# A change to a kernel

A Trainium2 kernel in raw Bass. Each change is traced through the code before it is run; then its result is given, and at the end why.

## The kernel

This version passes the check below. Parts that the changes do not touch are left out, as marked.

~~~python
from contextlib import ExitStack
import concourse.bass as bass
from concourse import mybir
F32 = mybir.dt.float32
I32 = mybir.dt.int32
U32 = mybir.dt.uint32
ALU = mybir.AluOpType
ACT = mybir.ActivationFunctionType
AX_X = mybir.AxisListType.X
P = 128
BIG = 1e30
LN_EPS = 1e-5
SOFTMAX_EPS = 1e-16
# ... lines 14 to 26 stand in the diff
    N, D = x.shape
    E = src.shape[0]
    H, C = att_src.shape
    NX = router_w.shape[0]
    TILES = -(-N // P)
    FULL = N // P
    LAST = N - FULL * P
    EC = E // CHUNKS
    BLK = P - 3
    KB = EC // BLK
    NB = E // BLK
    NW = TILES * WIN_PER_TILE
# ... lines 39 to 47 stand in the diff
            return ctx.enter_context(nc.sbuf_tensor(name, shape, dt))
        def sem(name):
# ... lines 50 to 70 stand in the diff
        work = sb("work", [P, 5 * SC])
        edges_i = work[0:2 * CHUNKS, 0:EC].bitcast(I32)
        edges_f = work[0:2 * CHUNKS, SC:SC + EC]
        att_bc = work[:, 2 * SC:2 * SC + 2 * H * C].rearrange("p (a n) -> p a n", a=2)
        att_junk = work[:, 2 * SC + 2 * H * C:2 * SC + 2 * H * C + C]
        ids_i = work[:, 4 * SC:4 * SC + NW * WINDOW // 2].bitcast(I32)
        buf_E = work[:, 0:EC]
        buf_keep = work[:, SC:SC + EC + 1]
        buf_reset = work[:, 2 * SC:2 * SC + EC + 1]
        buf_F = work[:, 3 * SC:3 * SC + EC]
        buf_B = work[:, 4 * SC:4 * SC + EC]
# ... lines 82 to 97 stand in the diff
        half = sb("half", [P, TILES])
        inv_tmp = sb("inv_tmp", [P, TILES])
# ... lines 100 to 121 stand in the diff
            sem("in_x"), sem("in_edges"), sem("in_att"), sem("in_W"), sem("in_weights"), sem("in_small"), sem("in_scan"))
        in_win = sem("in_win")
# ... lines 124 to 129 stand in the diff
        va_ready = sem("va_ready")
        xn_ready, xnT_done, xnT_ready, score_done, score_copied = (
            sem("xn_ready"), sem("xnT_done"), sem("xnT_ready"), sem("score_done"), sem("score_copied"))
        xn_stored = [sem(f"xn_stored{j}") for j in range(UNROLL)]
# ... lines 134 to 148 stand in the diff
        proj_done, tn_ready, tr_done, tT_ready = sem("proj_done"), sem("tn_ready"), sem("tr_done"), sem("tT_ready")
        logit_done, shift_ready, exp_ready = sem("logit_done"), sem("shift_ready"), sem("exp_ready")
        comb_ready, combT_done, combT_ready, b2_done = (
            sem("comb_ready"), sem("combT_done"), sem("combT_ready"), sem("b2_done"))
        hT_done, h_ready, y_done, y_free = sem("hT_done"), sem("h_ready"), sem("y_done"), sem("y_free")
        out_stored = [sem(f"out_stored{j}") for j in range(2)]
# ... lines 155 to 157 left out
        def _(sp):
            sp.dma_start(edges_i[0:CHUNKS, :], src.rearrange("(c j) -> c j", c=CHUNKS)).then_inc(in_edges, 16)
            sp.dma_start(edges_i[CHUNKS:, :], scan_dst).then_inc(in_edges, 16)
            sp.wait_ge(x_pad, 1)
            sp.dma_start(x_all[:, 0:FULL, :], x[0:FULL * P, :].rearrange("(t p) d -> p t d", p=P)).then_inc(in_x, 16)
            sp.dma_start(x_all[0:LAST, FULL, :], x[FULL * P:N, :]).then_inc(in_x, 16)
            sp.dma_start(W_sb[:, :, :], W.rearrange("(k p) n -> p k n", p=P)).then_inc(in_W, 16)
            for a, att in enumerate((att_src, att_dst)):
                sp.dma_start(att_bc[:, a, :], att.rearrange("h c -> (h c)").partition_broadcast(P)).then_inc(in_att, 16)
# ... lines 167 to 169 left out
            sp.dma_start(bias_bc[:, :], gnn_bias.partition_broadcast(P)).then_inc(in_small, 16)
            sp.dma_start(b2_sb[:, :], b2).then_inc(in_small, 16)
# ... lines 172 to 176 left out
            sp.wait_ge(scan_pad, 2)
            for h in range(H):
                r = h * CHUNKS
                sp.dma_start(dst_scan_i[r:r + CHUNKS, 1:EC + 1], scan_dst).then_inc(in_scan, 16)
                sp.dma_start(dst_scan_i[r + 1:r + CHUNKS, 0:1], scan_dst[0:CHUNKS - 1, EC - 1:EC],
# ... lines 182 to 206 stand in the diff
                             agg_table[bass.ds(n * 2 + j, 1), :, :].rearrange("t p n -> (t p) n")).then_inc(agg_in[j], 16)
            def store_out(j, n):
                sp.wait_ge(y_free, (n * 2 + (j + 1)) * NX + 2)
                sp.dma_start(out[bass.ds((n * 2 + j) * P, P), :], res[j][:, :]).then_inc(out_stored[j], 16)
            load_agg(0, 0)
            load_agg(1, 0)
            with sp.Fori(0, TILES // 2 - 1) as i:
                for j in range(2):
                    sp.wait_ge(proj_done, i * 2 + (j + 1))
# ... lines 216 to 218 left out
            last = TILES // 2
            sp.wait_ge(proj_done, TILES - 2)
# ... lines 221 to 223 left out
            sp.wait_ge(y_free, TILES * NX + 2)
            sp.dma_start(out[FULL * P:N, :], res[0][0:LAST, :]).then_inc(out_stored[0], 16)
            sp.wait_ge(out_stored[0], 16 * (last + 1))
            sp.wait_ge(out_stored[1], 16 * last)
        @block.gpsimd
        def _(pool):
            count = [0]
            def link(ins):
                count[0] += 1
                ins.then_inc(pool_chain, 1)
                pool.wait_ge(pool_chain, count[0])
            pool.memset(x_all[:, FULL, :], 0.0).then_inc(x_pad, 1)
            link(pool.memset(ident[:, :], 0.0))
            pool.affine_select(out=ident[:, :], in_=ident[:, :], compare_op=ALU.not_equal, fill=1.0, base=0,
# ... lines 238 to 243 stand in the diff
                link(pool.tensor_copy(node_ids[:, n * HALF_IDS:(n + 1) * HALF_IDS], ids_i[:, 0:HALF_IDS]))
# ... lines 245 to 282 stand in the diff
            pe.wait_ge(edges_ready, 1)
            for k in range(KB):
                m = pe.transpose(bank[k // 16][0:BLK, (k % 16) * 32:(k % 16) * 32 + 32],
                                 edges_f[:, k * BLK:(k + 1) * BLK], ident[0:32, 0:32])
            m.then_inc(edgesT_done, 1)
            pe.wait_ge(va_ready, 1)
            with pe.Fori(0, TILES // UNROLL) as i:
                for j in range(UNROLL):
                    pe.wait_ge(xn_ready, i * UNROLL + (j + 1))
                    pe.wait_ge(score_copied, i * UNROLL)
                    pe.transpose(bank[2 + j][:, 0:P], xn[j][:, 0:P], ident[:, :])
                    pe.transpose(bank[2 + j][:, P:D], xn[j][:, P:D], ident[:, :]).then_inc(xnT_done, 1)
                for j in range(UNROLL):
                    pe.wait_ge(xnT_ready, i * UNROLL + (j + 1))
                    for k in range(2):
# ... lines 298 to 308 stand in the diff
                pe.transpose(bank[0][0:1, P:2 * P], cols[:, 1:2], ident[:, :]).then_inc(row_done, 1)
                pe.wait_ge(row_ready, n + 1)
                pe.transpose(bank[1][:, 0:1], chain_rows[0:1, 3 * P + 1 + n % 2:4 * P + 1 + n % 2],
                             ident[0:1, 0:1]).then_inc(col_done, 1)
            pe.wait_ge(alpha_scan, 1)
            for k in range(KB):
                if k >= UNROLL:
                    pe.wait_ge(alpha_ready, k - UNROLL + 1)
# ... lines 317 to 349 stand in the diff
                pe.wait_ge(agg_in[j], (n + 1) * 16)
                for k in range(2):
                    for h in range(H):
                        m = pe.matmul(bank[0][:, 0:C], aggt[j][:, k * H + h, :], W_sb[:, k, h * C:(h + 1) * C],
# ... lines 354 to 403 left out
        def _(act):
            with act.Fori(0, TILES // UNROLL) as i:
                for j in range(UNROLL):
                    act.wait_ge(xnT_done, i * UNROLL + (j + 1))
                    act.copy(xnT[j][:, :], bank[2 + j][:, 0:D]).then_inc(xnT_ready, 1)
                for j in range(UNROLL):
# ... lines 410 to 419 stand in the diff
            for k in range(KB):
                act.wait_ge(alphaT_done, k + 1)
                act.copy(alpha_v[:, k, :, :], bank[2 + k % UNROLL][0:BLK, 0:P].rearrange("p (h c) -> p h c", h=H))\
                    .then_inc(alpha_ready, 1)
            act.sem_inc(acc_free, ACC_RING)
# ... lines 425 to 431 stand in the diff
                tile_out(0, i)
                tile_out(1, i)
            tile_out(0, TILES // 2)
            act.wait_ge(in_small, 16 * 6)
            def route(j, t):
                act.wait_ge(tr_done, t + 1)
                act.copy(tT[j][:, :, :], bank[1][:, 0:D].rearrange("p (k n) -> p k n", k=2)).then_inc(tT_ready, 1)
                act.wait_ge(shift_ready, t + 1)
                act.activation(small[j][:, 8:8 + NX], bank[1][:, D:D + NX], ACT.Exp, bias=small[j][:, 0:1],
                               accum_out=small[j][:, 1:2]).then_inc(exp_ready, 1)
            def mix(t):
                act.wait_ge(combT_done, t + 1)
                act.copy(combT[:, :], bank[1][0:NX, 384:384 + P]).then_inc(combT_ready, 1)
            def gelus(e, t):
                act.wait_ge(hT_done, t * NX + (e + 1))
# ... lines 447 to 465 left out
        def _(dve):
            count = [0]
            def link(ins):
                count[0] += 1
                ins.then_inc(dve_chain, 1)
                dve.wait_ge(dve_chain, count[0])
            dve.memset(zeros[:, :], 0.0).then_inc(zero_ready, 1)
            def inv_sqrt(chained, y, var, t, half_v):
                chained(dve.tensor_scalar(half_v, var, LN_EPS, None, ALU.add))
                chained(dve.tensor_single_scalar(t.bitcast(I32), half_v.bitcast(I32), 1, op=ALU.arith_shift_right))
                chained(dve.tensor_scalar(y.bitcast(I32), t.bitcast(I32), -1.0, RSQRT_MAGIC, ALU.mult, ALU.add))
                chained(dve.tensor_scalar(half_v, half_v, -0.5, None, ALU.mult))
                for _ in range(NEWTON_STEPS):
# ... lines 479 to 484 stand in the diff
            dve.tensor_copy(edges_f, edges_i).then_inc(edges_ready, 1)
            dve.wait_ge(in_x, 32)
            with dve.Fori(0, TILES) as t:
                dve.bn_stats(stats[:, bass.ds(t, 1), :].rearrange("p t s -> p (t s)"),
                             x_all[:, bass.ds(t, 1), :].rearrange("p t d -> p (t d)")).then_inc(dve_chain, 1)
            count[0] += TILES
            dve.wait_ge(dve_chain, count[0])
# ... lines 492 to 501 left out
            for a in range(2):
                for k in range(2):
                    for h in range(H):
                        link(dve.tensor_tensor_reduce(out=att_junk, in0=W_sb[:, k, h * C:(h + 1) * C],
                                                      in1=att_bc[:, a, h * C:(h + 1) * C], scale=1.0, scalar=0.0,
                                                      op0=ALU.mult, op1=ALU.add,
                                                      accum_out=va[:, k, a * H + h:a * H + h + 1]))
            dve.sem_inc(va_ready, 1)
            with dve.Fori(0, TILES // UNROLL) as i:
                for j in range(UNROLL):
                    dve.wait_ge(xn_stored[j], i * 16)
                    dve.wait_ge(xnT_done, i * UNROLL)
                    dve.tensor_scalar(xn[j][:, :].unsqueeze(1), x_all[:, bass.ds(i * UNROLL + j, 1), :],
                                      mean[:, bass.ds(i * UNROLL + j, 1)], rstd[:, bass.ds(i * UNROLL + j, 1)],
                                      ALU.subtract, ALU.mult).then_inc(xn_ready, 1)
# ... lines 517 to 548 stand in the diff
                turn[0] += 1
                r = (lambda a: a[:, ::-1]) if back else (lambda a: a)
                end = res_v[:, 0:1] if back else res_v[:, EC - 1:EC]
                link(dve.tensor_tensor_scan(r(res_v), r(data0), r(data1), init, op0, op1))
# ... lines 553 to 571 left out
            dve.tensor_tensor(buf_E, buf_E, buf_F, ALU.subtract).then_inc(exp_in, 1)
            dve.wait_ge(exp_out, 1)
            chained_scan(buf_F, buf_keep[:, 0:EC], buf_E, cols[:, 2:3], ALU.mult, ALU.add, 0.0, False)
            chained_scan(buf_B, buf_keep[:, 1:EC + 1], buf_E, cols[:, 3:4], ALU.mult, ALU.add, 0.0, True)
            link(dve.tensor_tensor(buf_B, buf_B, buf_E, ALU.subtract))
            link(dve.scalar_tensor_tensor(buf_F, buf_F, SOFTMAX_EPS, buf_B, ALU.add, ALU.add))
# ... lines 578 to 601 stand in the diff
            per_tile = head_links + route_links + begin_links
            start = count[0]
            def linker(t, at):
                k = [at]
                def link_t(ins, nop_after=False):
                    k[0] += 1
                    ins.then_inc(dve_chain, 1)
                    dve.wait_ge(dve_chain, t * per_tile + (start + k[0]))
                    if nop_after:
                        dve.sem_inc(dve_mark, 1)
# ... lines 612 to 691 left out
~~~

## The check

Each version is built for the chip and then run in the instruction-level simulator with its race detector on. The run must end, and the outputs must be finite and agree with the reference within bounds. A version can fail by a data race, a semaphore race, a deadlock, NaN or inf, wrong values, a read of memory that it has not written, or a refusal by the build. The simulator fills memory that was never written with NaN and refuses most reads of bytes that still belong to an earlier tile.

## Change 1, to the kernel above

~~~diff
--- before.py
+++ after.py
@@ -14,13 +14,15 @@
 NEG_SLOPE = 0.2
 RSQRT_MAGIC = float(0x5F3759DF)
 NEWTON_STEPS = 4
+STAGE2_LINKS = 6
 INV_SQRT_LINKS = 4 + 3 * NEWTON_STEPS
 CHUNKS = 16
 WINDOW = 16
 WIN_PER_TILE = P // WINDOW
 G_RING = 16
-IDX_GROUP = 4
+HALF = 8
 A_RING = 8
+GROUP = 4
 ACC_RING = 4
 UNROLL = 5
 def gat_moe_kernel(nc, x, src, dst, W, att_src, att_dst, gnn_bias, router_w, w1, b1, w2, b2, out):
@@ -39,9 +41,9 @@
     assert EC * CHUNKS == E and KB * BLK == EC and H * CHUNKS == P and H * WINDOW == P
     assert D == 2 * P and C == D and NB % G_RING == 0 and TILES % UNROLL == 0 and KB % UNROLL == 0
     assert TILES % 2 == 1 and WIN_PER_TILE % ACC_RING == 0
-    xn_table = nc.dram_tensor("xn_table", [TILES * P, D], F32).ap()
-    score_src_table = nc.dram_tensor("score_src_table", [TILES * P, H], F32).ap()
-    score_dst_table = nc.dram_tensor("score_dst_table", [TILES * P, H], F32).ap()
+    ROW = D + H
+    node_table = nc.dram_tensor("node_table", [TILES * P, ROW], F32).ap()
+    edge_rows = nc.dram_tensor("edge_rows", [CHUNKS, KB, P, D], F32).ap()
     agg_table = nc.dram_tensor("agg_table", [TILES, P, 2 * H * P], F32).ap()
     with ExitStack() as ctx:
         def sb(name, shape, dt=F32):
@@ -50,21 +52,42 @@
             return ctx.enter_context(nc.semaphore(name))
         x_all = sb("x_all", [P, TILES, D])
         W_sb = sb("W_sb", [P, 2, H * C])
-        w1_sb = sb("w1_sb", [P, NX, 2, D])
-        w2_sb = sb("w2_sb", [P, NX, 2, D])
+        expert_w = sb("expert_w", [P, 2, NX * 2 * D])
+        w1_sb = expert_w[:, 0, :].rearrange("p (e k n) -> p e k n", e=NX, k=2)
+        w2_sb = expert_w[:, 1, :].rearrange("p (e k n) -> p e k n", e=NX, k=2)
+        lo_hot = expert_w[0:BLK, 0, 0:HALF * P].rearrange("p (c n) -> p c n", n=P)
+        lo_hotT = [expert_w[:, 0, (1 + j) * HALF * P:(1 + j) * HALF * P + HALF * BLK] for j in range(2)]
+        hi_picked = expert_w[0:BLK, 1, 0:HALF * TILES * H].rearrange("p (c n) -> p c n", c=HALF)
+        hi_hot = expert_w[0:BLK, 1, 2048:2048 + HALF * TILES].rearrange("p (c n) -> p c n", c=HALF)
+        win_junk = expert_w[:, 1, 3072:3072 + NB]
         alpha = sb("alpha", [BLK, NB, H])
         dst_f = sb("dst_f", [BLK, NB])
-        src_b = sb("src_b", [BLK, NB], I32)
-        idx_k = sb("idx_k", [BLK, KB, 2 * CHUNKS], I32)
+        dst_rel = sb("dst_rel", [BLK, NB])
+        src_k = sb("src_k", [P, KB, CHUNKS], I32)
+        dst_k = sb("dst_k", [BLK, KB + 1, CHUNKS], I32)
+        dst_lo = sb("dst_lo", [BLK, KB + 1, CHUNKS])
+        dst_hi = sb("dst_hi", [BLK, KB + 1, CHUNKS])
         node_ids = sb("node_ids", [P, NW * WINDOW])
         ident = sb("ident", [P, P])
         win_end = sb("win_end", [1, NB + 1], I32)
+        win_f = sb("win_f", [1, NB + 1])
+        extra_f = sb("extra_f", [1, NB])
+        reach = sb("reach", [1, NB], I32)
+        extra_sum = sb("extra_sum", [1, NB + 1])
+        extra_before = sb("extra_before", [1, NB + 1], I32)
+        far_f = sb("far_f", [1, NB // GROUP])
+        far = sb("far", [1, NB // GROUP], I32)
+        win_cols = sb("win_cols", [P, 4])
+        win_blocks = sb("win_blocks", [1, 2 * P], I32)
+        ones_row = sb("ones_row", [1, P])
         bias_bc = sb("bias_bc", [P, D])
         router_sb = sb("router_sb", [P, 2, NX])
         b1_sb = sb("b1_sb", [P, NX, 2])
         b2_sb = sb("b2_sb", [NX, D])
         va = sb("va", [P, 2, 2 * H])
         expert_ids = sb("expert_ids", [P, NX])
+        win_ids = sb("win_ids", [P, 1])
+        win_ids_i = sb("win_ids_i", [P, 1], I32)
         expert_ids_i = sb("expert_ids_i", [P, NX], I32)
         zeros = sb("zeros", [P, D])
         SC = EC + 2
@@ -82,16 +105,24 @@
         dst_scan_f = work[:, 3 * SC:3 * SC + EC + 2]
         dst_scan_i = work[:, 4 * SC:4 * SC + EC + 2].bitcast(I32)
         o = 0
-        rows = work[0:BLK, o:o + G_RING * D].rearrange("p (s d) -> p s d", s=G_RING)
+        rows = work[:, o:o + G_RING * D].rearrange("p (s d) -> p s d", s=G_RING)
+        got_rows = [work[:, 3 * SC + j * HALF * ROW:3 * SC + (j + 1) * HALF * ROW].rearrange("p (s d) -> p s d", s=HALF)
+                    for j in range(2)]
         o += G_RING * D
-        spread = work[0:BLK, o:o + A_RING * P].rearrange("p (s n) -> p s n", s=A_RING)
-        o += A_RING * P
+        spread = work[0:BLK, o:o + A_RING * 2 * P].rearrange("p (s h d) -> p s h d", s=A_RING, h=H)
+        o += A_RING * 2 * P
+        extra = work[0:BLK, o:o + 2 * P].rearrange("p (s n) -> p s n", s=2)
+        o += 2 * P
         stage = [work[:, o + j * 2 * H * P:o + (j + 1) * 2 * H * P].rearrange("p (m n) -> p m n", n=P)
                  for j in range(2)]
         o += 4 * H * P
         aggt = [work[:, o + j * 2 * H * P:o + (j + 1) * 2 * H * P].rearrange("p (m n) -> p m n", n=P)
                 for j in range(2)]
-        assert o + 4 * H * P <= 5 * SC
+        o += 4 * H * P
+        tT = [work[:, o + j * D:o + (j + 1) * D].rearrange("p (k n) -> p k n", k=2) for j in range(2)]
+        o += 2 * D
+        h_sb = [work[:, o + j * D:o + (j + 1) * D].rearrange("p (k n) -> p k n", k=2) for j in range(2)]
+        assert o + 2 * D <= 5 * SC
         stats = sb("stats", [P, TILES, 6])
         mean = sb("mean", [P, TILES])
         rstd = sb("rstd", [P, TILES])
@@ -100,22 +131,19 @@
         xn = [sb(f"xn{j}", [P, D]) for j in range(UNROLL)]
         xnT = [sb(f"xnT{j}", [P, D]) for j in range(UNROLL)]
         score_all = sb("score_all", [P, TILES, 2 * H])
-        idx_stage = [sb(f"idx_stage{j}", [BLK, 2 * CHUNKS], I32) for j in range(UNROLL)]
-        got_src = [sb(f"got_src{j}", [BLK, CHUNKS, H]) for j in range(UNROLL)]
-        got_dst = [sb(f"got_dst{j}", [BLK, CHUNKS, H]) for j in range(UNROLL)]
-        edge_e = [sb(f"edge_e{j}", [BLK, P]) for j in range(UNROLL)]
+        idx_stage = [sb(f"idx_stage{j}", [P, HALF], I32) for j in range(2)]
+        edge_e = sb("edge_e", [BLK, P])
+        edge_z = sb("edge_z", [BLK, HALF, H])
+        score_d = [sb(f"score_d{j}", [BLK, HALF, H]) for j in range(2)]
         cols = sb("cols", [P, 8])
         chain_rows = sb("chain_rows", [1, 4 * P + 4])
-        idx_row = [sb(f"idx_row{j}", [BLK, IDX_GROUP], I32) for j in range(G_RING // IDX_GROUP)]
         y1 = [sb(f"y1_{j}", [P, D]) for j in range(2)]
         tn = [sb(f"tn{j}", [P, D]) for j in range(2)]
         res = [sb(f"res{j}", [P, D]) for j in range(2)]
         comb = [sb(f"comb{j}", [P, NX]) for j in range(2)]
         small = [sb(f"small{j}", [P, 80]) for j in range(2)]
         top_idx = [sb(f"top_idx{j}", [P, 8], U32) for j in range(2)]
-        tT = [sb(f"tT{j}", [P, 2, P]) for j in range(2)]
         combT = sb("combT", [NX, P])
-        h_sb = [sb(f"h_sb{j}", [P, 2, P]) for j in range(2)]
         banks = ctx.enter_context(nc.psum_tensor("banks", [P, 8, 512], F32))
         bank = [banks[:, j, :] for j in range(8)]
         in_x, in_edges, in_att, in_W, in_weights, in_small, in_scan = (
@@ -124,6 +152,7 @@
         dve_chain, pool_chain, act_chain = sem("dve_chain"), sem("pool_chain"), sem("act_chain")
         dve_mark, pool_mark = sem("dve_mark"), sem("pool_mark")
         consts_ready = sem("consts_ready")
+        scan_read = sem("scan_read")
         x_pad, zero_ready = sem("x_pad"), sem("zero_ready")
         edges_ready = sem("edges_ready")
         edgesT_done, idx_ready = sem("edgesT_done"), sem("idx_ready")
@@ -134,15 +163,22 @@
         tables_stored = sem("tables_stored")
         scan_pad = sem("scan_pad")
         idx_staged = sem("idx_staged")
-        got = [sem(f"got{j}") for j in range(UNROLL)]
+        got = [sem(f"got{j}") for j in range(2)]
+        rows_stored = [sem(f"rows_stored{j}") for j in range(2)]
+        got_used = [sem(f"got_used{j}") for j in range(2)]
+        lo_ready, loT_done, loT_ready = sem("lo_ready"), sem("loT_done"), sem("loT_ready")
+        hi_done, hi_read = sem("hi_done"), sem("hi_read")
         edge_ready, edgeT_done, edge_copied = sem("edge_ready"), sem("edgeT_done"), sem("edge_copied")
         col_ready, row_done, row_ready, col_done = sem("col_ready"), sem("row_done"), sem("row_ready"), sem("col_done")
         exp_in, exp_out = sem("exp_in"), sem("exp_out")
         alpha_scan, alphaT_done, alpha_ready = sem("alpha_scan"), sem("alphaT_done"), sem("alpha_ready")
+        win_row_ready, win_bc_done, win_cols_ready, win_row_done = (
+            sem("win_row_ready"), sem("win_bc_done"), sem("win_cols_ready"), sem("win_row_done"))
         win_ready = sem("win_ready")
-        rows_in = [sem(f"rows_in{j}") for j in range(G_RING)]
-        rows_free, spread_ready, spread_free = sem("rows_free"), sem("spread_ready"), sem("spread_free")
-        win_done, acc_free = sem("win_done"), sem("acc_free")
+        rows_in = [sem(f"rows_in{j}") for j in range(G_RING // GROUP)]
+        spread_ready, block_done = sem("spread_ready"), sem("block_done")
+        extra_ready, extra_free = sem("extra_ready"), sem("extra_free")
+        acc_free = sem("acc_free")
         stage_out = [sem(f"stage_out{j}") for j in range(2)]
         bias_added = sem("bias_added")
         agg_in = [sem(f"agg_in{j}") for j in range(2)]
@@ -182,25 +218,30 @@
                              allow_slow_non_contiguous=True).then_inc(in_scan, 16)
                 sp.dma_start(dst_scan_i[r:r + CHUNKS - 1, EC + 1:EC + 2], scan_dst[1:CHUNKS, 0:1],
                              allow_slow_non_contiguous=True).then_inc(in_scan, 16)
+            with sp.Fori(0, TILES // UNROLL) as i:
+                for j in range(UNROLL):
+                    sp.wait_ge(xn_ready, i * UNROLL + (j + 1))
+                    sp.dma_start(node_table[:, 0:D].rearrange("(t p) d -> t p d", p=P)[bass.ds(i * UNROLL + j, 1), :, :]
+                                 .rearrange("t p d -> (t p) d"), xn[j][:, :]).then_inc(xn_stored[j], 16)
+            sp.wait_ge(score_copied, TILES)
+            sp.dma_start(node_table[:, D:].rearrange("(t p) h -> p t h", p=P), score_all[:, :, 0:H]).then_inc(tables_stored, 16)
+            with sp.Fori(0, KB) as k:
+                for j in range(2):
+                    sp.wait_ge(got[j], k * (16 * HALF) + 16 * HALF)
+                    sp.dma_start(edge_rows.rearrange("c k p d -> k p c d")[bass.ds(k, 1), :, j * HALF:(j + 1) * HALF, :]
+                                 .rearrange("k p c d -> (k p) c d"), got_rows[j][:, :, 0:D]).then_inc(rows_stored[j], 16)
+            sp.wait_ge(alpha_ready, KB)
+            for j in range(2):
+                sp.wait_ge(rows_stored[j], 16 * KB)
             for e in range(NX):
                 sp.dma_start(w1_sb[:, e, :, :], w1[e].rearrange("(k p) n -> p k n", p=P)).then_inc(in_weights, 16)
                 sp.dma_start(w2_sb[:, e, :, :], w2[e].rearrange("(k p) n -> p k n", p=P)).then_inc(in_weights, 16)
-            with sp.Fori(0, TILES // UNROLL) as i:
-                for j in range(UNROLL):
-                    sp.wait_ge(xn_ready, i * UNROLL + (j + 1))
-                    sp.dma_start(xn_table.rearrange("(t p) d -> t p d", p=P)[bass.ds(i * UNROLL + j, 1), :, :]
-                                 .rearrange("t p d -> (t p) d"), xn[j][:, :]).then_inc(xn_stored[j], 16)
-            sp.wait_ge(score_copied, TILES)
-            sp.dma_start(score_src_table.rearrange("(t p) h -> p t h", p=P), score_all[:, :, 0:H]).then_inc(tables_stored, 16)
-            sp.dma_start(score_dst_table.rearrange("(t p) h -> p t h", p=P), score_all[:, :, H:]).then_inc(tables_stored, 16)
-            def store_stage(j, n):
-                sp.wait_ge(acc_free, (n * 2 + (j + 1)) * WIN_PER_TILE + ACC_RING)
-                sp.dma_start(agg_table[bass.ds(n * 2 + j, 1), :, :].rearrange("t p n -> (t p) n"),
-                             stage[j].rearrange("p m n -> p (m n)")).then_inc(stage_out[j], 16)
-            with sp.Fori(0, TILES // 2) as i:
-                store_stage(0, i)
-                store_stage(1, i)
-            store_stage(0, TILES // 2)
+            blocks = edge_rows.rearrange("c k p d -> p (c k) d")
+            with sp.Fori(0, NB // G_RING) as i:
+                for g in range(G_RING // GROUP):
+                    sp.wait_ge(block_done, i * G_RING + (g + 1) * GROUP)
+                    sp.dma_start(rows[:, g * GROUP:(g + 1) * GROUP, :],
+                                 blocks[:, bass.ds(i * G_RING + g * GROUP, GROUP), :]).then_inc(rows_in[g], 16)
             def load_agg(j, n):
                 sp.wait_ge(stage_out[j], (n + 1) * 16)
                 sp.dma_start(aggt[j].rearrange("p m n -> p (m n)"),
@@ -238,6 +279,8 @@
                                pattern=[[-1, P]], channel_multiplier=1).then_inc(consts_ready, 1)
             link(pool.iota(expert_ids_i[:, :], pattern=[[1, NX]], base=0, channel_multiplier=0))
             pool.tensor_copy(expert_ids[:, :], expert_ids_i[:, :]).then_inc(consts_ready, 1)
+            link(pool.iota(win_ids_i[:, :], pattern=[[0, 1]], base=0, channel_multiplier=1))
+            pool.tensor_copy(win_ids[:, :], win_ids_i[:, :]).then_inc(consts_ready, 1)
             HALF_IDS = NW * WINDOW // 2
             for n in range(2):
                 link(pool.iota(ids_i[:, 0:HALF_IDS], pattern=[[1, HALF_IDS]], base=n * HALF_IDS, channel_multiplier=0))
@@ -245,38 +288,33 @@
             pool.memset(dst_scan_i[:, 0:1], -1).then_inc(scan_pad, 1)
             pool.memset(dst_scan_i[:, EC + 1:EC + 2], -1).then_inc(scan_pad, 1)
             pool.wait_ge(idx_ready, 1)
-            pool.wait_ge(tables_stored, 32)
-            with pool.Fori(0, KB // UNROLL) as i:
-                for j in range(UNROLL):
-                    pool.wait_ge(edge_ready, i * UNROLL + j)
-                    pool.tensor_copy(idx_stage[j][:, :], idx_k[:, bass.ds(i * UNROLL + j, 1), :]).then_inc(idx_staged, 1)
-                    pool.wait_ge(idx_staged, i * UNROLL + (j + 1))
+            pool.wait_ge(tables_stored, 16)
+            for j in range(UNROLL):
+                pool.wait_ge(xn_stored[j], 16 * (TILES // UNROLL))
+            pool.wait_ge(scan_read, 1)
+            with pool.Fori(0, KB) as k:
+                for j in range(2):
+                    pool.wait_ge(rows_stored[j], k * 16)
+                    pool.wait_ge(got_used[j], k)
+                    pool.tensor_copy(idx_stage[j][:, :].unsqueeze(1), src_k[:, bass.ds(k, 1), j * HALF:(j + 1) * HALF])\
+                        .then_inc(idx_staged, 1)
+                    pool.wait_ge(idx_staged, k * 2 + (j + 1))
                     pool.sem_inc(pool_mark, 1)
-                    for c in range(CHUNKS):
-                        pool.indirect_dma_start(got_src[j][:, c, :], None, score_src_table,
+                    for c in range(HALF):
+                        pool.indirect_dma_start(got_rows[j][:, c, :], None, node_table,
                                                 bass.IndirectOffsetOnAxis(idx_stage[j][:, c:c + 1], 0)).then_inc(got[j], 16)
-                        pool.indirect_dma_start(got_dst[j][:, c, :], None, score_dst_table,
-                                                bass.IndirectOffsetOnAxis(idx_stage[j][:, CHUNKS + c:CHUNKS + c + 1], 0))\
-                            .then_inc(got[j], 16)
             pool.wait_ge(in_small, 16 * 6)
             with pool.Fori(0, TILES) as t:
                 pool.tensor_tensor(x_all[:, bass.ds(t, 1), :], x_all[:, bass.ds(t, 1), :], bias_bc[:, :].unsqueeze(1), ALU.add)\
                     .then_inc(bias_added, 1)
-            pool.wait_ge(alpha_ready, KB)
-            for j in range(UNROLL):
-                pool.wait_ge(xn_stored[j], 16 * (TILES // UNROLL))
-            with pool.Fori(0, NB // G_RING) as i:
-                for q in range(G_RING // IDX_GROUP):
-                    pool.wait_ge(rows_free, i * G_RING + (q * IDX_GROUP + IDX_GROUP - 1))
-                    pool.tensor_copy(idx_row[q][:, :], src_b[:, bass.ds(i * G_RING + q * IDX_GROUP, IDX_GROUP)])\
-                        .then_inc(idx_staged, 1)
-                    pool.wait_ge(idx_staged, i * (G_RING // IDX_GROUP) + (KB + q + 1))
-                    for k in range(IDX_GROUP):
-                        s = q * IDX_GROUP + k
-                        pool.wait_ge(rows_free, i * G_RING + (s + 1))
-                        pool.sem_inc(pool_mark, 1)
-                        pool.indirect_dma_start(rows[:, s, :], None, xn_table,
-                                                bass.IndirectOffsetOnAxis(idx_row[q][:, k:k + 1], 0)).then_inc(rows_in[s], 16)
+            def store_stage(j, n):
+                pool.wait_ge(acc_free, (n * 2 + (j + 1)) * WIN_PER_TILE + ACC_RING)
+                pool.dma_start(agg_table[bass.ds(n * 2 + j, 1), :, :].rearrange("t p n -> (t p) n"),
+                             stage[j].rearrange("p m n -> p (m n)")).then_inc(stage_out[j], 16)
+            with pool.Fori(0, TILES // 2) as i:
+                store_stage(0, i)
+                store_stage(1, i)
+            store_stage(0, TILES // 2)
         @block.tensor
         def _(pe):
             pe.wait_ge(consts_ready, 2)
@@ -298,11 +336,35 @@
                         m = pe.matmul(bank[2 + j][:, D:D + 2 * H], xnT[j][:, k * P:(k + 1) * P], va[:, k, :],
                                       start=(k == 0), stop=(k == 1))
                     m.then_inc(score_done, 1)
-            with pe.Fori(0, KB // UNROLL) as i:
-                for j in range(UNROLL):
-                    pe.wait_ge(edge_ready, i * UNROLL + (j + 1))
-                    pe.wait_ge(edge_copied, i * UNROLL)
-                    pe.transpose(bank[2 + j][:, 0:BLK], edge_e[j][:, :], ident[0:BLK, 0:BLK]).then_inc(edgeT_done, 1)
+            pe.wait_ge(win_row_ready, 1)
+            pe.matmul(bank[0][:, 0:NB], ones_row[0:1, :], win_f[0:1, 0:NB], start=True, stop=True).then_inc(win_bc_done, 1)
+            pe.wait_ge(win_cols_ready, 1)
+            for n in range(2):
+                m = pe.transpose(bank[1][0:1, n * P:(n + 1) * P], win_cols[:, n:n + 1], ident[:, :])
+            m.then_inc(win_row_done, 1)
+            pe.wait_ge(win_ready, 1)
+            pe.wait_ge(score_copied, TILES)
+            def turn_lo(j, n):
+                pe.wait_ge(lo_ready, n + 1)
+                pe.wait_ge(loT_ready, n)
+                for c in range(HALF):
+                    m = pe.transpose(bank[c // 4][:, (c % 4) * P:(c % 4) * P + BLK], lo_hot[:, c, :], ident[0:BLK, 0:BLK])
+                m.then_inc(loT_done, 1)
+            def pick_lo(j, n):
+                pe.wait_ge(loT_ready, n + 1)
+                pe.wait_ge(hi_read, n)
+                for c in range(HALF):
+                    m = pe.matmul(bank[2 + c // 2][0:BLK, (c % 2) * TILES * H:(c % 2 + 1) * TILES * H],
+                                  lo_hotT[j][:, c * BLK:(c + 1) * BLK], score_all[:, :, H:2 * H], start=True, stop=True)
+                m.then_inc(hi_done, 1)
+            turn_lo(0, 0)
+            with pe.Fori(0, KB) as k:
+                for j in range(2):
+                    turn_lo(1 - j, k * 2 + (j + 1))
+                    pick_lo(j, k * 2 + j)
+                pe.wait_ge(edge_ready, k + 1)
+                pe.wait_ge(edge_copied, k)
+                pe.transpose(bank[7][:, 0:BLK], edge_e[:, :], ident[0:BLK, 0:BLK]).then_inc(edgeT_done, 1)
             for n in range(4):
                 pe.wait_ge(col_ready, n + 1)
                 pe.transpose(bank[0][0:1, 0:P], cols[:, 0:1], ident[:, :])
@@ -317,33 +379,42 @@
                 pe.transpose(bank[2 + k % UNROLL][0:BLK, 0:P], buf_E[:, k * BLK:(k + 1) * BLK], ident[:, :])\
                     .then_inc(alphaT_done, 1)
             pe.wait_ge(alpha_ready, KB)
-            pe.wait_ge(win_ready, 1)
-            pe.sem_inc(rows_free, G_RING - 1)
-            pe.sem_inc(spread_free, A_RING)
-            def step(b_slot, w, s, first):
-                pe.wait_ge(spread_ready, s + 1)
-                for k in range(2):
-                    m = pe.matmul(banks[:, bass.ds(w % ACC_RING, 1), k * P:(k + 1) * P], rows[:, b_slot, k * P:(k + 1) * P],
-                                  spread[:, bass.ds(s % A_RING, 1), :], start=(first and k == 0), stop=True,
-                                  skip_group_check=True)
-                    if k == 0:
-                        m.then_inc(win_done if first else rows_free, 1)
-                m.then_inc(spread_free, 1)
+            pe.sem_inc(block_done, G_RING)
+            pe.sem_inc(extra_free, 2)
             pe.wait_ge(zero_ready, 1)
             pe.matmul(bank[0][:, 0:D], zeros[:, 0:P], zeros[:, :], start=True, stop=True, skip_group_check=True)
+            def add_to(window, slot, values, first):
+                for k in range(2):
+                    m = pe.matmul(banks[:, bass.ds(window % ACC_RING, 1), k * P:(k + 1) * P],
+                                  rows[0:BLK, slot, k * P:(k + 1) * P], values, start=(first and k == 0), stop=True,
+                                  skip_group_check=True)
+                return m
+            def add_block(i, slot):
+                w = pe.value_load(win_end[0:1, bass.ds(i * G_RING + slot, 1)], min_val=0, max_val=NW - 1)
+                pe.wait_ge(spread_ready, i * G_RING + (slot + 1))
+                a = spread[:, slot % A_RING, :, :]
+                add_to(w, slot, a[:, :, 0:WINDOW], False)
+                pe.wait_ge(acc_free, w + 2)
+                return w, add_to(w + 1, slot, a[:, :, WINDOW:2 * WINDOW], True)
             with pe.Fori(0, NB // G_RING) as i:
-                b0 = i * G_RING
-                w = pe.value_load(win_end[0:1, bass.ds(b0, 1)], min_val=0, max_val=NW - 1)
-                for k in range(G_RING):
-                    pe.wait_ge(rows_in[k], i * 16 + 16)
-                    step(k, w, b0 + k + w, False)
-                    w_end = pe.value_load(win_end[0:1, bass.ds(b0 + (k + 1), 1)], min_val=0, max_val=NW - 1)
-                    with pe.If(w_end > w):
-                        with pe.Fori(w + 1, w_end + 1) as v:
-                            pe.wait_ge(acc_free, v + 1)
-                            step(k, v, b0 + k + v, True)
-                    w = w_end
-            pe.drain().then_inc(win_done, 1)
+                for g in range(G_RING // GROUP):
+                    pe.wait_ge(rows_in[g], i * 16 + 16)
+                    is_far = pe.value_load(far[0:1, bass.ds(i * (G_RING // GROUP) + g, 1)], min_val=0, max_val=NW)
+                    with pe.If(is_far < 1):
+                        for slot in range(g * GROUP, (g + 1) * GROUP):
+                            add_block(i, slot)[1].then_inc(block_done, 1)
+                    with pe.Else():
+                        for slot in range(g * GROUP, (g + 1) * GROUP):
+                            w, _ = add_block(i, slot)
+                            to = pe.value_load(reach[0:1, bass.ds(i * G_RING + slot, 1)], min_val=0, max_val=NW - 1)
+                            before = pe.value_load(extra_before[0:1, bass.ds(i * G_RING + slot, 1)], min_val=0, max_val=NW)
+                            with pe.If(to > 1):
+                                with pe.Fori(2, to + 1) as d:
+                                    n = before + (d - 2)
+                                    pe.wait_ge(extra_ready, n + 1)
+                                    pe.wait_ge(acc_free, w + d + 1)
+                                    add_to(w + d, slot, extra[:, bass.ds(n % 2, 1), :], True).then_inc(extra_free, 1)
+                            pe.drain().then_inc(block_done, 1)
             pe.wait_ge(in_weights, 16 * 2 * NX)
             pe.wait_ge(acc_free, NW + ACC_RING)
             def project(j, n):
@@ -410,10 +481,18 @@
                     act.wait_ge(score_done, i * UNROLL + (j + 1))
                     act.copy(score_all[:, bass.ds(i * UNROLL + j, 1), :], bank[2 + j][:, D:D + 2 * H].unsqueeze(1))\
                         .then_inc(score_copied, 1)
-            with act.Fori(0, KB // UNROLL) as i:
-                for j in range(UNROLL):
-                    act.wait_ge(edgeT_done, i * UNROLL + (j + 1))
-                    act.copy(buf_E[:, bass.ds((i * UNROLL + j) * BLK, BLK)], bank[2 + j][:, 0:BLK]).then_inc(edge_copied, 1)
+            def copy_lo(j, n):
+                act.wait_ge(loT_done, n + 1)
+                for q in range(2):
+                    c = act.copy(lo_hotT[j][:, q * 4 * BLK:(q + 1) * 4 * BLK].rearrange("p (c n) -> p c n", c=4),
+                                 bank[q].rearrange("p (c n) -> p c n", c=4)[:, :, 0:BLK])
+                c.then_inc(loT_ready, 1)
+            copy_lo(0, 0)
+            with act.Fori(0, KB) as k:
+                copy_lo(1, k * 2 + 1)
+                copy_lo(0, k * 2 + 2)
+                act.wait_ge(edgeT_done, k + 1)
+                act.copy(buf_E[:, bass.ds(k * BLK, BLK)], bank[7][:, 0:BLK]).then_inc(edge_copied, 1)
             act.wait_ge(exp_in, 1)
             act.activation(buf_E[:, :], buf_E[:, :], ACT.Exp).then_inc(exp_out, 1)
             alpha_v = alpha[:, :, :].rearrange("p (c k) h -> p k h c", k=KB)
@@ -425,7 +504,8 @@
             def tile_out(j, n):
                 act.wait_ge(stage_out[j], n * 16)
                 for v in range(WIN_PER_TILE):
-                    act.wait_ge(win_done, (n * 2 + j) * WIN_PER_TILE + (v + 1))
+                    last = act.value_load(win_blocks[0:1, bass.ds((n * 2 + j) * WIN_PER_TILE + v, 1)], min_val=0, max_val=NB)
+                    act.wait_ge(block_done, last + G_RING)
                     act.copy(stage[j][:, :, v * WINDOW:(v + 1) * WINDOW],
                                  bank[v % ACC_RING][:, 0:2 * H * WINDOW].rearrange("p (m n) -> p m n", n=WINDOW)).then_inc(acc_free, 1)
             with act.Fori(0, TILES // 2) as i:
@@ -479,6 +559,9 @@
                     chained(dve.tensor_tensor(t, y, y, ALU.mult))
                     chained(dve.tensor_tensor(t, t, half_v, ALU.mult))
                     chained(dve.scalar_tensor_tensor(y, t, 1.5, y, ALU.add, ALU.mult))
+            link(dve.memset(ones_row[:, :], 1.0))
+            link(dve.memset(src_k[:, :, :], 0))
+            link(dve.memset(dst_k[:, :, :], 0))
             link(dve.memset(win_end[0:1, NB:NB + 1], NW - 1))
             link(dve.memset(win_end[0:1, 0:1], 0))
             dve.wait_ge(in_edges, 32)
@@ -517,32 +600,96 @@
             dve.wait_ge(edgesT_done, 1)
             for n, (k0, k1) in enumerate(((0, 16), (16, KB))):
                 v = bank[n][0:BLK, 0:(k1 - k0) * 32].rearrange("p (k c) -> p k c", c=32)
-                link(dve.tensor_copy(src_b[:, :].rearrange("p (c k) -> p k c", k=KB)[:, k0:k1, :], v[:, :, 0:CHUNKS]))
                 link(dve.tensor_copy(dst_f[:, :].rearrange("p (c k) -> p k c", k=KB)[:, k0:k1, :], v[:, :, CHUNKS:]))
-                link(dve.tensor_copy(idx_k[:, k0:k1, :], v))
+                link(dve.tensor_copy(dst_k[:, k0:k1, :], v[:, :, CHUNKS:]))
+                link(dve.tensor_copy(src_k[0:BLK, k0:k1, :], v[:, :, 0:CHUNKS]))
             dve.sem_inc(idx_ready, 1)
+            link(dve.tensor_single_scalar(dst_hi[:, :, :].bitcast(I32), dst_k[:, :, :], 7, op=ALU.arith_shift_right))
+            link(dve.tensor_single_scalar(dst_k[:, :, :], dst_k[:, :, :], P - 1, op=ALU.bitwise_and))
+            link(dve.tensor_copy(dst_lo[:, :, :], dst_k[:, :, :]))
+            link(dve.tensor_copy(dst_k[:, :, :], dst_hi[:, :, :].bitcast(I32)))
+            link(dve.tensor_copy(dst_hi[:, :, :], dst_k[:, :, :]))
             dve.wait_ge(in_win, 16)
-            dve.tensor_single_scalar(win_end[0:1, 1:NB], win_end[0:1, 1:NB], 4, op=ALU.arith_shift_right)\
-                .then_inc(win_ready, 1)
+            link(dve.tensor_single_scalar(win_end[0:1, 1:NB], win_end[0:1, 1:NB], 4, op=ALU.arith_shift_right))
+            dve.tensor_copy(win_f[:, :], win_end[:, :]).then_inc(win_row_ready, 1)
+            dve.wait_ge(win_row_ready, 1)
+            link(dve.tensor_tensor(extra_f[:, :], win_f[:, 1:NB + 1], win_f[:, 0:NB], ALU.subtract))
+            link(dve.tensor_scalar(extra_f[:, :], extra_f[:, :], 0.0, None, ALU.max))
+            link(dve.tensor_copy(reach[:, :], extra_f[:, :]))
+            link(dve.tensor_scalar(extra_f[:, :], extra_f[:, :], 1.0, 0.0, ALU.subtract, ALU.max))
+            link(dve.tensor_reduce(far_f[:, :], extra_f[:, :].rearrange("p (g b) -> p g b", b=GROUP), AX_X, ALU.max))
+            link(dve.tensor_copy(far[:, :], far_f[:, :]))
+            link(dve.memset(extra_sum[:, 0:1], 0.0))
+            link(dve.tensor_tensor_scan(extra_sum[:, 1:NB + 1], extra_f[:, :], extra_f[:, :], 0.0, ALU.add, ALU.bypass))
+            link(dve.tensor_copy(extra_before[:, :], extra_sum[:, :]))
+            dve.wait_ge(consts_ready, 3)
+            dve.wait_ge(win_bc_done, 1)
+            link(dve.scalar_tensor_tensor(dst_rel[:, :], bank[0][0:BLK, 0:NB], -float(WINDOW), dst_f[:, :], ALU.mult, ALU.add))
+            for n in range(2):
+                link(dve.tensor_scalar(win_cols[:, 2:3], win_ids[:, :], float(n * P), None, ALU.add))
+                link(dve.tensor_scalar(win_junk, bank[0][:, 0:NB], win_cols[:, 2:3], 0.0, ALU.is_le, ALU.add,
+                                       accum_out=win_cols[:, n:n + 1]))
+            dve.sem_inc(win_cols_ready, 1)
+            dve.wait_ge(win_row_done, 1)
+            dve.tensor_copy(win_blocks[:, :], bank[1][0:1, 0:2 * P]).then_inc(win_ready, 1)
             dve.wait_ge(in_scan, 16 * 3 * H)
             link(dve.tensor_copy(dst_scan_f, dst_scan_i))
             link(dve.tensor_tensor(buf_keep, dst_scan_f[:, 0:EC + 1], dst_scan_f[:, 1:EC + 2], ALU.is_equal))
+            dve.sem_inc(scan_read, 1)
             link(dve.tensor_scalar(buf_reset, buf_keep, 1.0, BIG, ALU.subtract, ALU.mult))
             link(dve.tensor_reduce(cols[:, 2:3], buf_keep[:, 0:EC], AX_X, ALU.min))
             link(dve.tensor_reduce(cols[:, 3:4], buf_keep[:, 1:EC + 1], AX_X, ALU.min))
             link(dve.tensor_scalar(cols[:, 4:6], cols[:, 2:4], 1.0, BIG, ALU.subtract, ALU.mult))
             base = count[0]
-            with dve.Fori(0, KB // UNROLL) as i:
-                for j in range(UNROLL):
-                    dve.wait_ge(got[j], i * (16 * 2 * CHUNKS) + 16 * 2 * CHUNKS)
-                    dve.wait_ge(edgeT_done, i * UNROLL)
-                    dve.tensor_tensor(got_src[j][:, :, :], got_src[j][:, :, :], got_dst[j][:, :, :], ALU.add)\
-                        .then_inc(dve_chain, 1)
-                    dve.wait_ge(dve_chain, i * UNROLL + (base + j + 1))
-                    dve.scalar_tensor_tensor(edge_e[j][:, :].rearrange("p (h c) -> p c h", h=H), got_src[j][:, :, :], NEG_SLOPE,
-                                             got_src[j][:, :, :], ALU.mult, ALU.max).then_inc(edge_ready, 1)
-            count[0] += KB
+            def one_hot_lo(k, j, n):
+                dve.wait_ge(loT_done, n)
+                dve.tensor_tensor(lo_hot[:, :, :], node_ids[0:BLK, 0:P].unsqueeze(1).to_broadcast([BLK, HALF, P]),
+                                  dst_lo[:, bass.ds(k, 1), j * HALF:(j + 1) * HALF].rearrange("p o c -> p (o c)")
+                                  .unsqueeze(2).to_broadcast([BLK, HALF, P]), ALU.is_equal).then_inc(lo_ready, 1)
+            def pick_hi(k, j, l):
+                l(dve.tensor_tensor(hi_hot[:, :, :], node_ids[0:BLK, 0:TILES].unsqueeze(1).to_broadcast([BLK, HALF, TILES]),
+                                    dst_hi[:, bass.ds(k, 1), j * HALF:(j + 1) * HALF].rearrange("p o c -> p (o c)")
+                                    .unsqueeze(2).to_broadcast([BLK, HALF, TILES]), ALU.is_equal))
+                dve.wait_ge(hi_done, k * 2 + (j + 1))
+                for q in range(HALF // 2):
+                    for c in range(2):
+                        m = dve.tensor_tensor(
+                            hi_picked[:, 2 * q + c, :].rearrange("p (t h) -> p t h", h=H),
+                            bank[2 + q][0:BLK, c * TILES * H:(c + 1) * TILES * H].rearrange("p (t h) -> p t h", h=H),
+                            hi_hot[:, 2 * q + c, :].unsqueeze(2).to_broadcast([BLK, TILES, H]), ALU.mult)
+                m.then_inc(hi_read, 1)
+                dve.wait_ge(hi_read, k * 2 + (j + 1))
+                l(dve.tensor_reduce(score_d[j][:, :, :], hi_picked[:, :, :].rearrange("p c (t h) -> p c h t", h=H),
+                                    AX_X, ALU.add))
+            def edge_score(k, j, l):
+                dve.wait_ge(got[j], k * (16 * HALF) + 16 * HALF)
+                dve.tensor_tensor(edge_z[:, :, :], got_rows[j][0:BLK, :, D:ROW], score_d[j][:, :, :], ALU.add)\
+                    .then_inc(got_used[j], 1)
+                dve.wait_ge(got_used[j], k + 1)
+                if j == 0:
+                    dve.wait_ge(edgeT_done, k)
+                l(dve.scalar_tensor_tensor(
+                    edge_e[:, :].rearrange("p (h c) -> p c h", h=H)[:, j * HALF:(j + 1) * HALF, :], edge_z[:, :, :],
+                    NEG_SLOPE, edge_z[:, :, :], ALU.mult, ALU.max))
+            one_hot_lo(0, 0, 0)
+            with dve.Fori(0, KB) as k:
+                at = [0]
+                def link_k(ins):
+                    at[0] += 1
+                    ins.then_inc(dve_chain, 1)
+                    dve.wait_ge(dve_chain, k * STAGE2_LINKS + (base + at[0]))
+                one_hot_lo(k, 1, k * 2 + 1)
+                pick_hi(k, 0, link_k)
+                one_hot_lo(k + 1, 0, k * 2 + 2)
+                pick_hi(k, 1, link_k)
+                edge_score(k, 0, link_k)
+                edge_score(k, 1, link_k)
+                dve.sem_inc(edge_ready, 1)
+                assert at[0] == STAGE2_LINKS
+            count[0] += KB * STAGE2_LINKS
             dve.wait_ge(edge_copied, KB)
+            for j in range(2):
+                dve.wait_ge(rows_stored[j], 16 * KB)
             turn = [0]
             def chained_scan(res_v, data0, data1, all_keep, op0, op1, init, back):
                 n = turn[0]
@@ -578,24 +725,33 @@
             link(dve.reciprocal(buf_F, buf_F))
             dve.tensor_tensor(buf_E, buf_E, buf_F, ALU.mult).then_inc(alpha_scan, 1)
             dve.wait_ge(alpha_ready, KB)
-            def spread_step(b, w, s):
-                dve.wait_ge(spread_free, s + 1)
-                dve.scalar_tensor_tensor(
-                    spread[:, bass.ds(s % A_RING, 1), :].rearrange("p o (h d) -> p (o h) d", h=H),
-                    node_ids[0:BLK, bass.ds(w * WINDOW, WINDOW)].unsqueeze(1).to_broadcast([BLK, H, WINDOW]),
-                    dst_f[:, bass.ds(b, 1)],
-                    alpha[:, bass.ds(b, 1), :].rearrange("p o h -> p (o h)").unsqueeze(2).to_broadcast([BLK, H, WINDOW]),
-                    ALU.is_equal, ALU.mult).then_inc(spread_ready, 1)
+            def alphas(b, width):
+                return alpha[:, bass.ds(b, 1), :].rearrange("p o h -> p (o h)").unsqueeze(2).to_broadcast([BLK, H, width])
             with dve.Fori(0, NB // G_RING) as i:
-                b0 = i * G_RING
-                w = dve.value_load(win_end[0:1, bass.ds(b0, 1)], min_val=0, max_val=NW - 1)
-                for k in range(G_RING):
-                    spread_step(b0 + k, w, b0 + k + w)
-                    w_end = dve.value_load(win_end[0:1, bass.ds(b0 + (k + 1), 1)], min_val=0, max_val=NW - 1)
-                    with dve.If(w_end > w):
-                        with dve.Fori(w + 1, w_end + 1) as v:
-                            spread_step(b0 + k, v, b0 + k + v)
-                    w = w_end
+                for g in range(G_RING // GROUP):
+                    for slot in range(g * GROUP, (g + 1) * GROUP):
+                        b = i * G_RING + slot
+                        dve.wait_ge(block_done, b + (1 + G_RING - A_RING))
+                        dve.scalar_tensor_tensor(
+                            spread[:, slot % A_RING, :, :],
+                            node_ids[0:BLK, 0:2 * WINDOW].unsqueeze(1).to_broadcast([BLK, H, 2 * WINDOW]),
+                            dst_rel[:, bass.ds(b, 1)], alphas(b, 2 * WINDOW), ALU.is_equal, ALU.mult).then_inc(spread_ready, 1)
+                    is_far = dve.value_load(far[0:1, bass.ds(i * (G_RING // GROUP) + g, 1)], min_val=0, max_val=NW)
+                    with dve.If(is_far > 0):
+                        for slot in range(g * GROUP, (g + 1) * GROUP):
+                            b = i * G_RING + slot
+                            to = dve.value_load(reach[0:1, bass.ds(b, 1)], min_val=0, max_val=NW - 1)
+                            before = dve.value_load(extra_before[0:1, bass.ds(b, 1)], min_val=0, max_val=NW)
+                            with dve.If(to > 1):
+                                with dve.Fori(2, to + 1) as d:
+                                    n = before + (d - 2)
+                                    dve.wait_ge(extra_free, n + 1)
+                                    dve.scalar_tensor_tensor(
+                                        extra[:, bass.ds(n % 2, 1), :].rearrange("p o (h d) -> p (o h) d", h=H),
+                                        node_ids[0:BLK, bass.ds(d * WINDOW, WINDOW)].unsqueeze(1)
+                                        .to_broadcast([BLK, H, WINDOW]),
+                                        dst_rel[:, bass.ds(b, 1)], alphas(b, WINDOW), ALU.is_equal, ALU.mult)\
+                                        .then_inc(extra_ready, 1)
             dve.sem_inc(y_free, 2)
             dve.wait_ge(bias_added, TILES)
             head_links, route_links, begin_links = 3 + INV_SQRT_LINKS, 11, 2
~~~

### Trace

1. Hunks in order.
 - Constants: `STAGE2_LINKS`, `HALF = 8`, `GROUP = 4`.
 - DRAM: one `node_table` with rows of D+H, plus `edge_rows`.
 - SBUF: `expert_w` holds the weights and, earlier, `lo_hot`, `lo_hotT`, `hi_picked`, `hi_hot` and `win_junk`. Window rows and `src_k`/`dst_k` are new.
 - `work`: `rows` on 128 partitions, `got_rows`, a wider `spread`, `extra`, `tT`, `h_sb`.
 - Semaphores: `rows_stored`, `got_used`, `scan_read`, the lo/hi set, `block_done`, the extra pair.
 - SP: stores tables and gathered rows, then loads weights and `rows`.
 - Pool: gathers whole rows and takes over `store_stage`.
 - PE: window broadcast, one-hot transposes, picks, `add_block`.
 - ACT: `copy_lo`; `tile_out` waits on `block_done`.
 - DVE: window tables, one-hot scores, two-window spread, extras.

2. Sizes. H*CHUNKS = P gives H = 8, and D = C = 256. The old assert needs 4096+1024+4096+4096 = 13312 <= 5*SC, so EC >= 2661. KB is a multiple of 5 and BLK = 125, so KB >= 25, while the two edge-transpose banks allow at most 32. The new total is 4096+2048+256+4096+4096+512+512 = 15616. At KB = 25, 5*SC = 15635, which fits. NB = 400, or 480 at KB = 30, stays under 512 PSUM columns. For TILES = 25, a pick bank holds 2*200 columns and `hi_picked` takes 1600 < 2048. NX is not printed, so the upper end of `win_junk` is not judged.

3. Does the gather overwrite live scan data? `got_rows` starts at 3*SC = 9381 and ends at 13605, over `dst_scan_f` and `dst_scan_i`. Pool waits `scan_read`, raised after the linked `buf_keep` compare. Later rounds wait `rows_stored[j]` >= 16k and `got_used[j]` >= k, so both readers are past. `chained_scan` reuses the area only after `rows_stored[j]` reaches 16*KB. Closed.

4. Can `got[j]` be met by mixed increments? Eight DMAs give 128 per trip, both waiters ask for (k+1)*128, and the next trip starts only after both have moved on. The Trainium skill (DMA: Bandwidth & Descriptors) warns against partial counts on a shared semaphore; here only the full sum is used. `node_table` is complete first: `tables_stored` 16 and every `xn_stored[j]`. Partitions 125..127 of `src_k` come from the memset 0, so those indices are written.

5. One-hot pipeline. Writing `lo_hot` for n waits `loT_done` n. PE turn n waits `loT_ready` n. ACT overwrites `lo_hotT[0]` for n = 2 after turn 2, which PE issues after pick 0; matmuls complete in program order. Picks wait `hi_read` n before reusing banks 2..5. At k = KB-1, `one_hot_lo(k + 1, 0, ...)` reads index KB, inside KB+1 and zeroed through `dst_k`. The links are 2+2+1+1 = 6. Edge transposes use bank 7 with `edge_copied` k. Closed.

6. Weights over the one-hot scratch: SP waits `alpha_ready` KB and both `rows_stored`, which lie after ACT's last `copy_lo(0, 2*KB)` and DVE's last pick. Closed. `rows` follow the same waits. In trip 1, group 0 asks `block_done` 20 = the 16 preset plus four finished blocks.

7. Spread ring: block b waits b+9, i.e. b-7 blocks done beyond the preset 16, so block b-8 is finished. Correct. Does `start=True` for w+1 destroy sums? If two blocks share w, the earlier adds only zeros to w+1, since the next block starts in w. When the next block starts in w+1, it adds with start False. The start clears a whole bank, but w+1 has a different bank from w. The values hold.

8. Window release. ACT presets `acc_free` to 4 and adds one per copied window. It copies window v after `act.wait_ge(block_done, last + G_RING)`, where `last` counts the blocks whose start window is <= v (`ALU.is_le`). For a middle block starting at w, `pe.wait_ge(acc_free, w + 2)` needs windows up to w-3. Their counts involve earlier blocks only. Fine.

9. Can a far block wait for itself? In the Else branch, `pe.wait_ge(acc_free, w + d + 1)` stands before `pe.drain().then_inc(block_done, 1)`. With block b starting in w and `to` >= 2, window w counts b as well, so it needs `block_done` >= b+1+16. Until the drain the value is b+16. ACT can copy 0..w-1, leaving `acc_free` at w+4. d = 2 needs w+3 and passes; d = 3 needs w+4 and passes; d = 4 needs w+5 and does not. So any block with `to` >= 4 stops for ever. The removed code signalled `win_done` at each new window's first matmul, inside the block, which avoided this.

10. Does such a block occur? `win_end[NB]` is set to NW-1, so the last block must reach the last padded window. N is not printed, but TILES is an odd multiple of 5 and `LAST` rows are partial. With KB = 25, E = 50000, and TILES = 25 means N between 3073 and 3199. A degree of 16 would give N = 3125. Then NW-1 = 199, real nodes end in window 195, and the last 125 edges cover about 8 nodes, so w is 194 or 195 and `to` is 5 or 4. PE waits for window w, ACT for the last block, and neither moves. Only an N whose last real window lies within about three of the padded end escapes.

11. Remaining places. The extra ring preset 2 with `extra_free` n+1 is sound. `store_stage` on Pool waits `acc_free`, and `load_agg` waits `stage_out`; the order across queues is by semaphore. `win_blocks` reaches ACT through `win_ready`, PE's turn and `loT_done`.

12. The races examined close. The single fault is the circular wait between the far branch's `acc_free` and the `block_done` behind its drain. It holds on every schedule once the final block spans four further windows, which the padding makes likely; the unprinted N leaves the doubt. The forecast is a hang near the last block.

Verdict before the run: it deadlocks (chance of passing: 35 in 100).

### Result

The version deadlocked.

~~~text
DeadlockException: Deadlock detected!
simulate(): machine quiescent with 8 timeline(s) still parked — deadlock:
  Core 0: PE waits for ACT, ACT waits for PE.
  The program has branches, so an instruction said to be still to come may never run.
  Core 0: PE is stuck at I-7384 (FusedRegOps, just before kernel.py:388): acc_free (Sem170) is 198 and must be >= 199. ACT I-4526 (TensorCopy, kernel.py:509) would add 1, but ACT is stuck at it; 5 more instructions would add to it.
  Core 0: ACT is stuck at I-4526 (TensorCopy, kernel.py:509): block_done (Sem167) is 415 and must be >= 416. PE I-778 (Matmult, kernel.py:388) adds 1 on each pass of its loop, and PE is stuck in that loop at I-7384; 31 more instructions would add to it.
  Core 0: DVE is stuck at I-6512 (TensorScalarPtr, kernel.py:774): proj_done (Sem176) is 0 and must be >= 1. PE I-3696 (Matmult, kernel.py:424) would add 1, but comes 28 instructions after I-7384, where PE is stuck; 2 more instructions would add to it.
  Core 0: SP is stuck at I-7041 (FusedRegOps, just before kernel.py:247): proj_done (Sem176) is 0 and must be >= 1. PE I-3696 (Matmult, kernel.py:424) would add 1, but comes 28 instructions after I-7384, where PE is stuck; 2 more instructions would add to it.
  Core 0: PL is stuck at I-466 (DMACopy, kernel.py:312): acc_free (Sem170) is 198 and must be >= 204. ACT I-4526 (TensorCopy, kernel.py:509) would add 1, but ACT is stuck at it; 5 more instructions would add to it.
~~~

## Trying a fix

Step 9 found this: in block 399, `w` 194 and `d` 4 make PE's `acc_free` target 199. ACT holds 198, wanting `block_done` 416 for window 194, while the drain leaves it at 415. ACT needs `extra_free`, which counts the adds inside a far block.

~~~diff
--- before.py
+++ after.py
@@ -505,6 +505,13 @@
                 act.wait_ge(stage_out[j], n * 16)
                 for v in range(WIN_PER_TILE):
-                    last = act.value_load(win_blocks[0:1, bass.ds((n * 2 + j) * WIN_PER_TILE + v, 1)], min_val=0, max_val=NB)
-                    act.wait_ge(block_done, last + G_RING)
+                    last = act.value_load(win_blocks[0:1, bass.ds((n * 2 + j) * WIN_PER_TILE + v, 1)], min_val=1, max_val=NB)
+                    to = act.value_load(reach[0:1, bass.ds(last - 1, 1)], min_val=0, max_val=NW - 1)
+                    with act.If(to > 1):
+                        before = act.value_load(extra_before[0:1, bass.ds(last - 1, 1)], min_val=0, max_val=NW)
+                        w = act.value_load(win_end[0:1, bass.ds(last - 1, 1)], min_val=0, max_val=NW - 1)
+                        act.wait_ge(extra_free, before + 3)
+                        act.wait_ge(extra_free, before + ((n * 2 + j) * WIN_PER_TILE + (v + 1)) - w)
+                    with act.Else():
+                        act.wait_ge(block_done, last + G_RING)
                     act.copy(stage[j][:, :, v * WINDOW:(v + 1) * WINDOW],
                                  bank[v % ACC_RING][:, 0:2 * H * WINDOW].rearrange("p (m n) -> p m n", n=WINDOW)).then_inc(acc_free, 1)
~~~

For a far block, window v now waits for the preset 2 plus `before` plus the larger of 1 and v-w-1 extras. At `d`, PE needs window w+d-4, whose extras are complete, so the circle is broken. Rows and spread keep the drained `block_done`. `min_val=1` holds because `win_end[0]` is 0. Risks are ACT's new branches and registers, subtraction of two loaded values, and a fault in the unseen later stages. Chance of passing: 76 in 100.

The patched version ran through, but was refused by a rule of the check.

~~~text
negative_wait: it waits on a semaphore against a negative constant, or a register that may be negative, for which a chip waits for ever: leave such a wait out: ['Activation_tmp_4239', 'Activation_tmp_4309', 'Activation_tmp_4379', 'Activation_tmp_4449', 'Activation_tmp_4519', 'Activation_tmp_4589', 'Activation_tmp_4659', 'Activation_tmp_4729', 'Activation_tmp
loaded_wait: it waits on a semaphore against a value that is loaded from memory and that nothing bounds; a chip waits for ever on a negative one: load it with value_load(min_val=, max_val=), which asserts them, or wait against max(value, 0): ['Activation_tmp_4239', 'Activation_tmp_4309', 'Activation_tmp_4379', 'Activation_tmp_4449', 'Activation_tmp_4519', 'Activation_tmp_4589', 'Activation_tmp_4659', 'Activation_tmp_4729', 'Activation_tmp
~~~

### A second try, on top of the first

The run ended, so the circle of PE and ACT is gone; the first try's patch fell short in how it wrote a wait. The check refuses ACT waits against a register that may be negative or that nothing bounds. The likely one subtracts the loaded `w`: `before + ((n * 2 + j) * WIN_PER_TILE + (v + 1)) - w` has lower bound 1-(NW-1), although each far block gives at least 1. A repair can use a sum of bounded, nonnegative parts. DVE can store `extra_before` - `win_end` + NW per block, from 1 to NW, in the spent `extra_f`, costing no SBUF. `extra_free` must then start NW higher, and each wait on it must move by NW. PE's preset runs in steps of WIN_PER_TILE, an amount below the G_RING already used.

~~~diff
--- before.py
+++ after.py
@@ -382,4 +382,6 @@
             pe.sem_inc(block_done, G_RING)
             pe.sem_inc(extra_free, 2)
+            for _ in range(TILES):
+                pe.sem_inc(extra_free, WIN_PER_TILE)
             pe.wait_ge(zero_ready, 1)
             pe.matmul(bank[0][:, 0:D], zeros[:, 0:P], zeros[:, :], start=True, stop=True, skip_group_check=True)
@@ -509,7 +511,7 @@
                     with act.If(to > 1):
                         before = act.value_load(extra_before[0:1, bass.ds(last - 1, 1)], min_val=0, max_val=NW)
-                        w = act.value_load(win_end[0:1, bass.ds(last - 1, 1)], min_val=0, max_val=NW - 1)
-                        act.wait_ge(extra_free, before + 3)
-                        act.wait_ge(extra_free, before + ((n * 2 + j) * WIN_PER_TILE + (v + 1)) - w)
+                        offset = act.value_load(extra_f[:, :].bitcast(I32)[0:1, bass.ds(last - 1, 1)], min_val=0, max_val=NW)
+                        act.wait_ge(extra_free, before + (NW + 3))
+                        act.wait_ge(extra_free, offset + ((n * 2 + j) * WIN_PER_TILE + (v + 1)))
                     with act.Else():
                         act.wait_ge(block_done, last + G_RING)
@@ -630,4 +632,7 @@
             link(dve.tensor_tensor_scan(extra_sum[:, 1:NB + 1], extra_f[:, :], extra_f[:, :], 0.0, ALU.add, ALU.bypass))
             link(dve.tensor_copy(extra_before[:, :], extra_sum[:, :]))
+            link(dve.tensor_tensor(extra_sum[:, 0:NB], extra_sum[:, 0:NB], win_f[:, 0:NB], ALU.subtract))
+            link(dve.tensor_scalar(extra_sum[:, 0:NB], extra_sum[:, 0:NB], float(NW), None, ALU.add))
+            link(dve.tensor_copy(extra_f[:, :].bitcast(I32), extra_sum[:, 0:NB]))
             dve.wait_ge(consts_ready, 3)
             dve.wait_ge(win_bc_done, 1)
@@ -753,5 +758,5 @@
                                 with dve.Fori(2, to + 1) as d:
                                     n = before + (d - 2)
-                                    dve.wait_ge(extra_free, n + 1)
+                                    dve.wait_ge(extra_free, n + (NW + 1))
                                     dve.scalar_tensor_tensor(
                                         extra[:, bass.ds(n % 2, 1), :].rearrange("p o (h d) -> p (o h) d", h=H),
~~~

The extras needed are `before` + v - w - 1. Adding the preset NW + 2 gives the stored offset plus v + 1, with no subtraction left. PE raises the semaphore by TILES * WIN_PER_TILE = NW, and DVE's wait moves by the same amount. The new row is linked before `win_ready`, through which ACT is ordered. Remaining risks are the load from a bitcast row and the bounds rule seeing through the sum. Chance of passing: 85 in 100.

The patched version passed the check.

The run confirms that the far block no longer waits for itself and that the bounded sums satisfy the wait rule; the patched version was not run on a chip. It cures the fault. Near blocks keep `block_done`. The floor `before + (NW + 3)` makes ACT copy windows w and w+1 of a far block only after its first extra add, since `extra_free` does not count the two adds of `add_block`. The printed lines show no other place to mend.

## Why change 1 failed

The rule comes from the code: an increment placed behind a wait cannot satisfy that wait. A chip would hang too, since this is the unsatisfiable set of waits that the Trainium skill (Debugging Trainium Hangs) lists; it was not run there. In the first kernel `win_done` rose at each new window's first matmul, inside the block.

The trace in hindsight. Step 9 decided it: the `acc_free` levels it derived for `d` = 4 are those of the message. Step 10 named block and span correctly: of its "w is 194 or 195 and `to` is 5 or 4", the run had 194 and 5. It rested on a guessed N and degree; the result settles the doubt about the unprinted N. The trace named no second fault, and the patched version passed without a further repair to the change.

To carry over. When a completion count moves from each window to each block, check the block that spans the most windows, the padded last one included, for a slot wait that stands before the increment which frees those slots.
